# A change to a kernel

A Trainium2 kernel in raw Bass. Each change is traced through the code before it is run; then its result is given, and at the end why.

## The inputs

The reference program's inputs, by name, type and shape:

~~~text
L0_attn_X: float32 [8, 256, 256]
L0_attn_Wq: float32 [256, 256]
L0_attn_bq: float32 [256]
L0_attn_Wk: float32 [256, 256]
L0_attn_bk: float32 [256]
L0_attn_Wv: float32 [256, 256]
L0_attn_bv: float32 [256]
L0_attn_Wo: float32 [256, 256]
L0_attn_bo: float32 [256]
L0_ffn_gate_w: float32 [14, 256]
L0_ffn_cls_w: float32 [14, 256]
L0_ffn_extra_scale: float32 [14]
L0_ffn_extra_bias: float32 [14]
L0_ffn_wg: float32 [14, 176, 256]
L0_ffn_wu: float32 [14, 176, 256]
L0_ffn_wd: float32 [14, 256, 176]
L0_ffn_sg: float32 [352, 256]
L0_ffn_su: float32 [352, 256]
L0_ffn_sd: float32 [256, 352]
L0_c: float32 [8, 256]
L0_wmod: float32 [256, 1536]
~~~

## The kernel

This version passes the check below. Parts that the changes do not touch are left out, as marked.

~~~python
from contextlib import ExitStack
import concourse.bass as bass
import concourse.mybir as mybir
import numpy as np
F32, F32R, I32, U32 = mybir.dt.float32, mybir.dt.float32r, mybir.dt.int32, mybir.dt.uint32
ACT = mybir.ActivationFunctionType
ALU = mybir.AluOpType
AX = mybir.AxisListType
ds = bass.ds
P = 128
BATCH, SEQ, HID = 8, 256, 256
HEADS, HDIM = 16, 16
T = BATCH * SEQ
TILES = T // P
TPB = SEQ // P
KC = HID // P
# ... lines 17 to 19 left out
BLOCKS = (2 * T + EXPERTS * (P - 1)) // P
# ... lines 21 to 28 left out
PARTS = 3 * HDIM
STACK = PARTS + 2
ROWS_OF = 64
PAIRS = HEADS // 2
# ... lines 33 to 38 stand in the diff
SHARED_ROWS = [P, P, SHARED - 2 * P]
X_CHUNKS = ((0, 2), (2, 4), (4, 8), (8, 16))
X_CHUNK_OF = (0, 1, 2, 2, 3, 3, 3, 3)
def adaln_block(nc, x_d, bqk_d, wq_d, wk_d, wv_d, bv_d, wo_d, bo_d, route_d, escale_d, ebias_d,
                wgu_d, wd_d, sgu_d, sd_d, ct_d, wmod_d, out_d):
    mod_scr = nc.dram_tensor("mod_scr", (BATCH, 4 * HID), F32, kind="Internal").ap()
# ... lines 45 to 50 left out
    def flag(name):
        return ctx.enter_context(nc.semaphore(name))
    with ctx:
        x = sb("x", [P, TILES, HID])
        h2 = sb("h2", [P, TILES, HID])
        ident = sb("ident", [P, P])
        with nc.sbuf_tensor("at_pos", [P, 2 * TILES, P], F32R) as at_pos:
            with nc.sbuf_tensor("in_block", [P, 2 * TILES, BLOCKS + 1], F32R) as in_block:
                pass
        mod3 = sb("mod3", [P, BATCH, 3, HID])
        gates = sb("gates", [P, BATCH, HID])
# ... lines 62 to 68 left out
        lg = sb("lg", [P, TILES, 2 * EXPERTS])
        escale = sb("escale", [P, EXPERTS])
# ... lines 71 to 82 stand in the diff
        siluc = sb1("siluc", [P, KC, BATCH])
        sa = sb1("sa", [P, KC, BATCH])
        ca1 = sb1("ca1", [P, KC, BATCH])
        modr = h2[0:BATCH, 0:6, :].rearrange("b m d -> b (m d)")
        sgn = h2[0:BATCH, 6:8, :]
        minus = h2[0:BATCH, 8:10, :]
        bqk = sb1("bqk", [P, 4])
# ... lines 90 to 92 left out
        hT = [sb1(f"hT{i}", [P, KC, SEQ]) for i in range(2)]
        qk_hi = sb1("qk_hi", [P, 4, SEQ], F32R)
        qk_lo = sb1("qk_lo", [P, 4, SEQ], F32R)
        mx = [sb1(f"mx{i}", [P, TPB, HEADS]) for i in range(2)]
        mrow = sb1("mrow", [HEADS, 2, SEQ], F32R)
        OT = sb1("OT", [P, 4, SEQ])
        rs = sb1("rs", [P, TPB, HEADS])
# ... lines 100 to 105 stand in the diff
        sgT = [sb2(f"sgT{i}", [P, 3, CHUNK]) for i in range(2)]
        sup = [sb2(f"sup{i}", [P, CHUNK]) for i in range(2)]
# ... lines 108 to 126 left out
        before = sb2("before", [P, EXPERTS + 1, EXPERTS])
# ... lines 128 to 147 left out
        picked = wgu[:].rearrange("p k e n -> p (k e n)")[:, 0:TILES * 2 * HID].rearrange("p (c t d) -> p c t d", t=TILES, c=2)
        phase2.close()
# ... lines 150 to 156 stand in the diff
            half = (h2Ta, h2Tb)[tokens.start // (T // 2)]
            return half[:, k, tokens.start % (T // 2):(tokens.stop - 1) % (T // 2) + 1]
# ... lines 159 to 165 left out
        ident_done, neghalf_set = flag("ident_done"), flag("neghalf_set")
        keys_set, vst_set = flag("keys_set"), flag("vst_set")
# ... lines 168 to 174 left out
        ps_mod, ps_cols = flag("ps_mod"), flag("ps_cols")
        mod_raw, floor_step, modr_done, cols_done = flag("mod_raw"), flag("floor_step"), flag("modr_done"), flag("cols_done")
        mod_stored = flag("mod_stored")
        modb_in = [flag(f"modb_in{i}") for i in range(2)]
        z1_done = flag("z1_done")
        psT, psQ, psK, psV = flag("psT"), flag("psQ"), flag("psK"), flag("psV")
        hT_done = flag("hT_done")
        q_hi, q_lo, k_hi, k_lo, v_done = flag("q_hi"), flag("q_lo"), flag("k_hi"), flag("k_lo"), flag("v_done")
        moved_q, moved_k = flag("moved_q"), flag("moved_k")
        psMax, max_done = flag("psMax"), flag("max_done")
        psM, m_hi, m_lo = flag("psM"), flag("m_hi"), flag("m_lo")
        mrow_in = flag("mrow_in")
        psS, exp_done = flag("psS"), flag("exp_done")
        psPV, pv_evac = flag("psPV"), flag("pv_evac")
        psOT, rs_done, on_done = flag("psOT"), flag("rs_done"), flag("on_done")
        psOnT, onT_evac = flag("psOnT"), flag("onT_evac")
        psWo, wo_evac = flag("psWo"), flag("wo_evac")
        ga_done, x1_done = flag("ga_done"), flag("x1_done")
# ... lines 193 to 212 left out
        LAST = BATCH - 1
        def after(eng, done, n):
            if n > 0:
                eng.wait_ge(done, n)
        def move_part(eng, stack, split, i, done):
            for e in range(2):
# ... lines 219 to 224 stand in the diff
            eng.wait_ge(gu_evac, HEAD + 2 * (j + 1))
            if j > 0:
                eng.wait_ge(sg_mul, j)
            eng.tensor_tensor(sgT[c % 2][0:rows, m, :], sgT[c % 2][0:rows, m, :], sup[j % 2][0:rows, :], ALU.mult
                              ).then_inc(sg_mul, 1)
        def blocks(eng, body):
# ... lines 231 to 241 left out
        def _(sp):
# ... lines 243 to 250 left out
            sp.dma_start(wmod[:, :, 0:2 * HID], wmod_src[:, :, 0:2 * HID]).then_inc(wmod_in, 16)
            sp.dma_start(wq[:], wq_d.rearrange("(k p) n -> p k n", p=P)).then_inc(wq_in, 16)
            sp.dma_start(wk[:], wk_d.rearrange("(k p) n -> p k n", p=P)).then_inc(wk_in, 16)
            load_x(1)
            load_x(2)
            for tile, src, n in ((bvb, bv_d, HID), (bob, bo_d, HID), (escale, escale_d, EXPERTS), (ebias, ebias_d, EXPERTS)):
# ... lines 257 to 282 stand in the diff
                             h2[:, b * TPB:(b + 1) * TPB, :]).then_inc(h2_out, 16)
            move_queries(0)
            move_keys(0)
            load_x(3)
# ... lines 287 to 319 stand in the diff
            for b in range(LAST - 1, BATCH):
                store_h2(b)
# ... lines 322 to 339 left out
        def _(pe):
# ... lines 341 to 346 left out
            def modulation_rows(n):
                for k in range(KC):
                    mm = pe.matmul(MOD_ROWS[n][0:BATCH, :], siluc[:, k, :], wmod[:, k, n * 512:n * 512 + 512],
                                   start=(k == 0), stop=(k == KC - 1))
                mm.then_inc(ps_mod, 1)
            def turn_tokens(b, out):
                pe.wait_ge(z1_done, (b + 1) * 2)
                for t in range(TPB):
                    for k in range(KC):
                        mm = pe.transpose(out[:, k * SEQ + t * P:k * SEQ + t * P + P], z1[:, t, k * P:k * P + P], ident[:])
                mm.then_inc(psT, 1)
            def project(b, w, out, c):
                for k in range(KC):
# ... lines 360 to 387 stand in the diff
                    if h == 0:
                        pe.wait_ge(moved_q, MOVED * (b + 1))
                        pe.wait_ge(moved_k, MOVED * (b + 1))
                    after(pe, max_done, b * HEADS + h - 1)
                rows = slice(ROWS_OF * e, ROWS_OF * e + PARTS)
                mm = pe.matmul(SM[e][:, qt * SEQ:(qt + 1) * SEQ], qst[b % STACKS][rows, pair, qt * P:qt * P + P],
                               kst[b % STACKS][rows, pair, :], start=True, stop=True)
                if qt == TPB - 1:
                    mm.then_inc(psMax, 1)
            def max_unit(m):
                max_half(m // HEADS, m % HEADS, 0)
                max_half(m // HEADS, m % HEADS, 1)
# ... lines 400 to 412 stand in the diff
                               qst[b % STACKS][rows, pair, :], start=True, stop=True)
                if kt == TPB - 1:
                    mm.then_inc(psS, 1)
            def weigh(b, g):
                if g == 0:
                    pe.wait_ge(v_done, b + 1)
                if g % 2 == 0:
                    after(pe, pv_evac, 2 * b + g // 2)
                pe.wait_ge(exp_done, b * HEADS + 4 * g + 4)
                for kt in range(TPB):
                    for j in range(4):
                        mm = pe.matmul(PV[32 * j:32 * j + 32, (g % 2) * SEQ:(g % 2 + 1) * SEQ],
                                       vst[b % 3][:, kt, 4 * g + j, :], probs[:, (g % 2) * 4 + j, kt, :],
                                       start=(kt == 0), stop=(kt == TPB - 1))
                mm.then_inc(psPV, 1)
            def turn_output(b):
# ... lines 429 to 435 stand in the diff
                    mm.then_inc(psOT, 1)
            def turn_back(b):
                pe.wait_ge(on_done, (b + 1) * 2)
                for t in range(TPB):
# ... lines 440 to 453 stand in the diff
                    pe.wait_ge(max_done, BATCH * HEADS)
                else:
                    pe.wait_ge(h2T_done, b)
                for k in range(KC):
                    for t in range(TPB):
                        mm = pe.transpose(SM[0][:, k * SEQ + t * P:k * SEQ + t * P + P], h2[:, b * TPB + t, k * P:k * P + P], ident[:])
                mm.then_inc(psT2, 1)
            def router(b):
# ... lines 462 to 464 left out
                after(pe, r_evac, b)
                for t in range(TPB):
                    at = (b * TPB + t) * P
                    for k in range(KC):
# ... lines 469 to 524 stand in the diff
                    m = b * HEADS + h + LEAD
                    if m < BATCH * HEADS:
                        bm, hm = m // HEADS, m % HEADS
# ... lines 528 to 530 left out
                        score_half(b, h, 1)
# ... lines 532 to 568 stand in the diff
                        if h in (13, 15):
                            router(h // 2 - 6)
                    if b == LAST:
                        if h in (0, 3, 7, 12):
                            turn_second((0, 3, 7, 12).index(h) + 2)
# ... lines 574 to 576 left out
            def gate_up(j, sides=(0, 1)):
# ... lines 578 to 582 left out
                elif j < 2:
                    pe.wait_ge((exp_done, pv_evac)[j], BATCH * (HEADS, 2)[j])
                    pe.wait_ge(on_done, 2 * (BATCH - 1 + j))
# ... lines 586 to 606 left out
            pe.wait_ge(sgu_in, 16)
# ... lines 608 to 615 stand in the diff
            gate_up(1)
            turn_second(LAST)
            router(LAST)
# ... lines 619 to 690 left out
        def _(act):
            act.dma_start(x[:, 0:2, :], x_d[0:2 * P, :].rearrange("(t p) d -> p t d", p=P)).then_inc(x_in[0], 16)
            act.dma_start(bqk[:], bqk_d).then_inc(bqk_in, 16)
            act.dma_start(wv[:], wv_d.rearrange("(k p) n -> p k n", p=P)).then_inc(wv_in, 16)
            act.dma_start(wo[:], wo_d.rearrange("(k p) n -> p k n", p=P)).then_inc(wo_in, 16)
            act.wait_ge(ct_in, 16)
            act.activation(esc[:], ct[:], ACT.Exp, scale=-1.0).then_inc(esc_done, 1)
            act.wait_ge(wq_in, 16)
            act.activation(wq[:], wq[:], ACT.Copy, scale=HDIM ** -0.5).then_inc(wq_scaled, 1)
            act.wait_ge(cols_done, 3)
            def modulate(b, turned):
                act.wait_ge(psT, b + 1)
                after(act, psV, b - 1)
                for k in range(KC):
# ... lines 705 to 725 stand in the diff
                if j == 0:
                    after(act, psPV, b * 4 + (g - 1))
                act.activation(probs[:, (g % 2) * 4 + j], ST[h % 2][:], ACT.Exp).then_inc(exp_done, 1)
            def keep_weighed(b, half):
                act.wait_ge(psPV, b * 4 + (2 * half + 2))
                after(act, psOT, b * 2)
                act.activation(OT[:, 2 * half:2 * half + 2, :], PV[:], ACT.Copy).then_inc(pv_evac, 1)
            def keep_turned_output(b):
# ... lines 734 to 769 stand in the diff
                rows = SHARED_ROWS[m]
# ... lines 771 to 776 left out
                act.activation(sup[j % 2][0:rows, :], GATE_UP[j % 2][1][0:rows, :], ACT.Copy).then_inc(gu_evac, 1)
            def keep_down(c):
                for half in range(2):
                    act.wait_ge(ps_dn, HEAD + c * 2 + half + 1)
                    act.activation(zsh[:, c * CT + 2 * half:c * CT + 2 * half + 2, :], DOWN[half][:], ACT.Copy).then_inc(z_evac, 1)
# ... lines 782 to 784 left out
            act.wait_ge(x1_done, BATCH)
# ... lines 786 to 799 left out
            def keep_rows(n, u):
                act.wait_ge(psRows, n + 1)
                act.wait_ge(psGU, HEAD + n - 1)
                act.activation(hbT[u][:], ROWS[u][:, 0:HID], ACT.Copy).then_inc(hbT_done, 1)
# ... lines 804 to 818 left out
        def _(dve):
            for i in range(2):
                dve.memset(kst[i][:].bitcast(F32), 1.0).then_inc(keys_set, 1)
            def statistics(b):
                tiles = range(b * TPB, (b + 1) * TPB)
                dve.wait_ge(x_in[X_CHUNK_OF[b]], 16)
                for t in tiles:
                    dve.bn_stats(stats[:, t, :], x[:, t, :]).then_inc(stat_step, 1)
                dve.wait_ge(stat_step, 4 * b + 2)
                for t in tiles:
                    dve.bn_aggr(mv[:, t, :], stats[:, t, :]).then_inc(stat_step, 1)
# ... lines 830 to 832 left out
            dve.tensor_scalar(esc[:], esc[:], 1.0, None, ALU.add).then_inc(siluc_step, 1)
# ... lines 834 to 837 left out
            def normalise(b):
                dve.wait_ge(rstd_done, b + 1)
                after(dve, psT, b)
                for t in range(TPB):
                    at = b * TPB + t
                    dve.tensor_scalar(z1[:, t, :], x[:, at, :], mv[:, at, 0:1], rstd[:, at:at + 1],
                                      ALU.subtract, ALU.mult).then_inc(z1_done, 1)
            def modulation_columns():
                dve.wait_ge(ps_cols, 1)
                dve.tensor_copy(sa[:].rearrange("p k b -> p (k b)"), C[:, 0:KC * BATCH]).then_inc(cols_done, 1)
                dve.tensor_scalar(ca1[:].rearrange("p k b -> p (k b)"), C[:, KC * BATCH:2 * KC * BATCH], 1.0, None,
                                  ALU.add).then_inc(cols_done, 1)
                dve.wait_ge(bqk_in, 16)
                dve.tensor_scalar(bqk[:, 0:2], bqk[:, 0:2], HDIM ** -0.5, None, ALU.mult).then_inc(cols_done, 1)
            def modulation_rows():
                dve.wait_ge(mod_raw, 3)
                for n, at in enumerate((2 * HID, 5 * HID)):
                    g = modr[:, at:at + HID]
                    dve.tensor_scalar(sgn[:, n, :], g, 0.0, 2.0, ALU.is_ge, ALU.mult).then_inc(floor_step, 1)
                    dve.tensor_scalar(minus[:, n, :], g, -1.0, 0.25, ALU.mult, ALU.max).then_inc(floor_step, 1)
                    dve.wait_ge(floor_step, 3 * n + 2)
                    dve.tensor_tensor(g, g, minus[:, n, :], ALU.max).then_inc(floor_step, 1)
                    dve.wait_ge(floor_step, 3 * n + 3)
                    dve.scalar_tensor_tensor(out=g, in0=sgn[:, n, :], scalar=-1.0, in1=g, op0=ALU.add, op1=ALU.mult
                                             ).then_inc(modr_done, 1)
# ... lines 863 to 878 stand in the diff
                dve.tensor_tensor(vst[b % 3][:, :, :, 0:HDIM], out[:].rearrange("p (t h d) -> p t h d", t=TPB, h=HEADS),
                                  bvb[:].rearrange("p (o h d) -> p o h d", o=1, h=HEADS).to_broadcast((P, TPB, HEADS, HDIM)),
                                  ALU.add).then_inc(v_done, 1)
            def max_unit(m):
                b, h = m // HEADS, m % HEADS
                e, pair = h % 2, h // 2
                if h == 0:
                    after(dve, psM, b - 1)
                dve.wait_ge(psMax, m + 1)
                at = PAIRS * e + pair
                dve.tensor_reduce(mx[b % 2][:, :, at], SM[e][:].rearrange("p (t k) -> p t k", t=TPB),
# ... lines 890 to 897 stand in the diff
                first, last = b * TPB, (b + 1) * TPB
# ... lines 899 to 903 left out
            def normalise2(b):
                dve.wait_ge(rstd2_done, 2 * b + 2)
                for t in range(b * TPB, (b + 1) * TPB):
                    dve.tensor_scalar(h2[:, t, :], x[:, t, :], mv[:, t, 0:1], rstd[:, t:t + 1],
                                      ALU.subtract, ALU.mult).then_inc(z2_done, 1)
            def weighed_by_sum(b):
                for qt, turned in enumerate((C, A)):
                    dve.wait_ge(psOT, b * 2 + (qt + 1))
                    heads = turned[:].rearrange("p (h d) -> p h d", h=HEADS)
                    dve.reciprocal(rs[:, qt, :], heads[:, :, HDIM]).then_inc(rs_done, 1)
                    dve.wait_ge(rs_done, b * 2 + (qt + 1))
                    if qt == 0:
                        after(dve, psOnT, b)
                    dve.tensor_tensor(On[:, qt, :].rearrange("p (h d) -> p h d", h=HEADS), heads[:, :, 0:HDIM],
                                      rs[:, qt, :].rearrange("p (h o) -> p h o", o=1).to_broadcast((P, HEADS, HDIM)),
                                      ALU.mult).then_inc(on_done, 1)
            def keep_attention(b):
                dve.wait_ge(psWo, b + 1)
# ... lines 922 to 925 left out
            def residual(b):
                dve.wait_ge(modb_in[b % 2], (b // 2 + 1) * 32)
                dve.wait_ge(wo_evac, b + 1)
                dve.tensor_tensor(att[:], att[:], mod3[:, b:b + 1, 0, :].to_broadcast((P, TPB, HID)), ALU.mult).then_inc(ga_done, 1)
                dve.wait_ge(ga_done, b + 1)
                tiles = x[:, b * TPB:(b + 1) * TPB, :]
                dve.tensor_tensor(tiles, att[:], tiles, ALU.add).then_inc(x1_done, 1)
            def modulate2(b):
# ... lines 934 to 936 left out
                dve.tensor_tensor(tiles, tiles, mod3[:, b:b + 1, 2, :].to_broadcast((P, TPB, HID)), ALU.mult).then_inc(h2_step, 1)
                dve.wait_ge(h2_step, b + 1)
                dve.tensor_tensor(tiles, tiles, mod3[:, b:b + 1, 1, :].to_broadcast((P, TPB, HID)), ALU.add).then_inc(h2_done, 1)
            def keep_turned(b):
                dve.wait_ge(psT2, b + 1)
                dve.tensor_copy(h2T(slice(0, KC), slice(b * SEQ, (b + 1) * SEQ)), SM[0][:].rearrange("p (k t) -> p k t", k=KC)).then_inc(h2T_done, 1)
# ... lines 943 to 948 left out
            statistics(1)
            normalise(1)
            dve.memset(kst[2][:].bitcast(F32), 1.0).then_inc(keys_set, 1)
            keep_q_lo(0)
# ... lines 953 to 981 stand in the diff
                    m = b * HEADS + h + LEAD
                    if m < BATCH * HEADS:
# ... lines 984 to 1005 stand in the diff
                        if h in (13, 15):
                            keep_logits(h // 2 - 6)
                    if b == LAST:
                        if h in (1, 3, 8, 12):
                            keep_turned((1, 3, 8, 12).index(h) + 2)
# ... lines 1011 to 1147 left out
            def add(t):
                dve.wait_ge(gated, t + 1)
                dve.tensor_tensor(x[:, t, :], x[:, t, :], picked[:, 1, t, :], ALU.add).then_inc(result_done, 1)
# ... lines 1151 to 1154 left out
            for t in range(TILES):
                dve.wait_ge(weighted, t + 1)
                dve.scalar_tensor_tensor(out=picked[:, 1, t, :], in0=picked[:, 1, t, :], scalar=wsel[:, 1, t:t + 1],
                                         in1=picked[:, 0, t, :], op0=ALU.mult, op1=ALU.add).then_inc(summed, 1)
# ... lines 1159 to 1163 left out
        def _(pool):
            pool.memset(ident[:], 0.0).then_inc(ident_step, 1)
            pool.wait_ge(ident_step, 1)
            pool.affine_select(out=ident[:], in_=ident[:], compare_op=ALU.not_equal, fill=1.0, base=0,
                               pattern=[[-1, P]], channel_multiplier=1).then_inc(ident_done, 1)
            pool.memset(neghalf[:], -0.5).then_inc(neghalf_set, 1)
            def deviation(b):
                pool.wait_ge(stat_step, 4 * (b + 1))
                tiles = slice(b * TPB, (b + 1) * TPB)
                pool.tensor_scalar(rstd[:, tiles], mv[:, tiles, 1], EPS, None, ALU.add).then_inc(rstd_step, 1)
                pool.wait_ge(rstd_step, b + 1)
                pool.tensor_tensor(rstd[:, tiles], rstd[:, tiles], neghalf[:, tiles], ALU.pow).then_inc(rstd_done, 1)
            def normalise(b):
                pool.wait_ge(rstd_done, b + 1)
                pool.wait_ge(psT, b)
                for t in range(b * TPB, (b + 1) * TPB):
                    pool.tensor_scalar(z1[:, t % TPB, :], x[:, t, :], mv[:, t, 0:1], rstd[:, t:t + 1],
                                       ALU.subtract, ALU.mult).then_inc(z1_done, 1)
            for i in range(3):
                pool.memset(vst[i][:], 1.0).then_inc(vst_set, 1)
            pool.wait_ge(neghalf_set, 1)
# ... lines 1185 to 1190 stand in the diff
                pool.tensor_tensor(att[:], att[:], mod3[:, b:b + 1, 0, :].to_broadcast((P, TPB, HID)), ALU.mult
                                   ).then_inc(ga_done, 1)
                pool.wait_ge(ga_done, b + 1)
                tiles = x[:, b * TPB:(b + 1) * TPB, :]
                pool.tensor_tensor(tiles, att[:], tiles, ALU.add).then_inc(x1_done, 1)
            def deviation2(b):
                tiles = slice(b * TPB, (b + 1) * TPB)
                pool.wait_ge(stat2_step, 4 * (b + 1))
                pool.tensor_scalar(rstd[:, tiles], mv[:, tiles, 1], EPS, None, ALU.add).then_inc(rstd2_done, 1)
                pool.wait_ge(rstd2_done, 2 * b + 1)
                pool.tensor_tensor(rstd[:, tiles], rstd[:, tiles], neghalf[:, tiles], ALU.pow).then_inc(rstd2_done, 1)
            def normalise2(b):
                pool.wait_ge(rstd2_done, 2 * b + 2)
                for t in range(b * TPB, (b + 1) * TPB):
                    pool.tensor_scalar(h2[:, t, :], x[:, t, :], mv[:, t, 0:1], rstd[:, t:t + 1],
                                       ALU.subtract, ALU.mult).then_inc(z2_done, 1)
# ... lines 1207 to 1226 left out
            pool.wait_ge(psWo, BATCH)
# ... lines 1228 to 1294 left out
~~~

## The check

Each version is built for the chip and then run in the instruction-level simulator with its race detector on. The run must end, and the outputs must be finite and agree with the reference within bounds. A version can fail by a data race, a semaphore race, a deadlock, NaN or inf, wrong values, a read of memory that it has not written, or a refusal by the build. The simulator fills memory that was never written with NaN and refuses most reads of bytes that still belong to an earlier tile.

## Change 1, to the kernel above

~~~diff
--- before.py
+++ after.py
@@ -33,6 +33,8 @@
 STACKS = 4
 LEAD = 23
 MOVED = 6 * 16
+WARM_UP = 28
+MOD_STEPS = (4, 6, 10)
 EPS = 1e-5
 HEAD = 4
 ROUTED = 6
@@ -71,12 +73,14 @@
         ebias = sb("ebias", [P, EXPERTS])
         def sb1(name, shape, dt=F32):
             return sb(name, shape, dt, phase1)
-        stacks = [sb1(f"{side}st{i}", [P, PAIRS, SEQ], F32R) for i in range(STACKS) for side in "qk"]
+        stacks = [sb1(f"{side}st{i}", [P, PAIRS, SEQ], F32R) for i in range(STACKS - 1) for side in "qk"]
+        with nc.sbuf_tensor("wmod", [P, KC, 6 * HID], F32) as wmod:
+            pass
+        stacks += [sb1(f"{side}st{STACKS - 1}", [P, PAIRS, SEQ], F32R) for side in "qk"]
         qst, kst = stacks[0::2], stacks[1::2]
         probs = sb1("probs", [P, 8, TPB, SEQ])
         vst = [sb1(f"vst{i}", [P, TPB, HEADS, 32]) for i in range(3)]
         wq, wk, wv, wo = (sb1(n, [P, KC, HID]) for n in ("wq", "wk", "wv", "wo"))
-        wmod = probs[:].rearrange("p j t q -> p (j t q)")[:, 0:KC * 6 * HID].rearrange("p (k n) -> p k n", k=KC)
         ct = sb1("ct", [P, KC, BATCH])
         esc = sb1("esc", [P, KC, BATCH])
         rec = sb1("rec", [P, KC, BATCH])
@@ -100,6 +104,8 @@
         On = sb1("On", [P, TPB, HID])
         OnT = sb1("OnT", [P, KC, SEQ])
         att = sb1("att", [P, TPB, HID])
+        other_hi = OT[:].bitcast(F32R)
+        other_lo = probs[:, 6:8].rearrange("p j t q -> p (j t) q").bitcast(F32R)
         phase1.close()
         def sb2(name, shape, dt=F32):
             return sb(name, shape, dt, phase2)
@@ -150,7 +156,7 @@
         bank = [ctx.enter_context(nc.psum_tensor(f"bank{i}", [P, 512], F32)) for i in range(8)]
         ST, SM, PV = bank[0:2], bank[2:4], bank[4]
         A, B, C = bank[5], bank[6], bank[7]
-        MOD_ROWS = (bank[0], bank[1], bank[4])
+        MOD_ROWS = (A, C, A)
         GATE_UP, DOWN, COUNTS, TABLE = (bank[0:2], bank[4:6]), bank[6:8], bank[2], bank[3]
         ROWS, GU, PROD, OUT = bank[0:2], bank[2:4], bank[4:6], bank[6:8]
         def h2T(k, tokens):
@@ -219,6 +225,12 @@
                 row = ROWS_OF * e + i
                 eng.dma_start(stack[row:row + 3 * HDIM - 2:3].bitcast(F32),
                               split[:, e, :].bitcast(F32)).then_inc(done, 16)
+        def split_of(b):
+            return (other_hi, other_lo) if b == 1 else (qk_hi[:], qk_lo[:])
+        def q_bank(b):
+            return ST[0] if b == 1 else A
+        def k_bank(b):
+            return ST[1] if b == 1 else B
         def gate_times_up(eng, j):
             c, m = j // 3, j % 3
             rows = SHARED_ROWS[m]
@@ -257,26 +269,35 @@
                 sp.dma_start(tile[:], src.rearrange("(o n) -> o n", o=1).to_broadcast((P, n))).then_inc(bias_in, 16)
             def move_queries(b):
                 after(sp, psS, HEADS * (b - STACKS + 1))
+                if b == STACKS - 1:
+                    sp.wait_ge(ps_mod, 3)
+                hi, lo = split_of(b)
                 sp.wait_ge(q_hi, 2 * (b + 1))
                 for i in (1, 2):
-                    move_part(sp, qst[b % STACKS], qk_hi[:, 0:2], i, moved_q)
+                    move_part(sp, qst[b % STACKS], hi[:, 0:2], i, moved_q)
                 sp.wait_ge(q_lo, 2 * (b + 1))
-                move_part(sp, qst[b % STACKS], qk_lo[:, 0:2], 0, moved_q)
+                move_part(sp, qst[b % STACKS], lo[:, 0:2], 0, moved_q)
             def move_keys(b):
                 after(sp, psS, HEADS * (b - STACKS + 1))
                 sp.wait_ge(keys_set, min(b + 1, STACKS))
+                hi, lo = split_of(b)
                 sp.wait_ge(k_hi, 2 * (b + 1))
-                for i in (0, 1):
-                    move_part(sp, kst[b % STACKS], qk_hi[:, 2:4], i, moved_k)
+                if b > 0:
+                    for i in (0, 1):
+                        move_part(sp, kst[b % STACKS], hi[:, 2:4], i, moved_k)
                 sp.wait_ge(k_lo, 2 * (b + 1))
-                move_part(sp, kst[b % STACKS], qk_lo[:, 2:4], 2, moved_k)
+                move_part(sp, kst[b % STACKS], lo[:, 2:4], 2, moved_k)
             def place_maxima(b):
                 for done, part in ((m_hi, 0), (m_lo, 1)):
                     sp.wait_ge(done, b + 1)
-                    for e in range(2):
-                        row = ROWS_OF * e + PARTS + part
-                        sp.dma_start(qst[b % STACKS][row:row + 1].bitcast(F32),
-                                     mrow[PAIRS * e:PAIRS * (e + 1), part, :].bitcast(F32)).then_inc(mrow_in, 16)
+                    sp.dma_start(qst[b % STACKS][PARTS + part:ROWS_OF + PARTS + part + 1:ROWS_OF].bitcast(F32),
+                                 mrow[:, part, :].bitcast(F32)).then_inc(mrow_in, 16)
+            def load_rows(b):
+                after(sp, x1_done, b - 1)
+                sp.dma_start(mod3[:, b:b + 1].rearrange("p b m d -> p (b m d)"), mod_scr[b:b + 1, 0:3 * HID].to_broadcast(
+                    (P, 3 * HID))).then_inc(modb_in[b % 2], 16)
+                sp.dma_start(gates[:, b:b + 1].rearrange("p b d -> p (b d)"), mod_scr[b:b + 1, 3 * HID:4 * HID].to_broadcast(
+                    (P, HID))).then_inc(modb_in[b % 2], 16)
             def store_h2(b):
                 sp.wait_ge(h2_done, b + 1)
                 sp.dma_start(h2_rows[b * SEQ:(b + 1) * SEQ, :].rearrange("(t p) d -> p t d", p=P),
@@ -287,33 +308,31 @@
             sp.dma_start(wmod[:, :, 2 * HID:6 * HID], wmod_src[:, :, 2 * HID:6 * HID]).then_inc(wmod_rows_in, 16)
             move_queries(1)
             move_keys(1)
+            place_maxima(0)
             move_queries(2)
             move_keys(2)
-            place_maxima(0)
             for b in range(BATCH):
                 if b == LAST:
                     sp.wait_ge(psS, HEADS * LAST)
                     sp.dma_start(sgu[:], sgu_d.rearrange("(k p) n -> p k n", p=P)).then_inc(sgu_in, 16)
                     for done in range(LAST - 2):
                         store_h2(done)
+                if 1 <= b and b + 2 < BATCH:
+                    move_queries(b + 2)
                 if b + 3 < BATCH:
                     move_keys(b + 3)
+                if b >= 1:
+                    load_rows(b - 1)
+                if b + 1 < BATCH:
+                    place_maxima(b + 1)
                 if b == 0:
-                    sp.wait_ge(modr_done, 3)
-                    sp.dma_start(mod_scr, modr[:, 2 * HID:6 * HID]).then_inc(mod_stored, 16)
                     sp.dma_start(route_w[:], route_d.rearrange("(k p) n -> p k n", p=P)).then_inc(shared_w_in, 16)
                     for m, rows in enumerate(SHARED_ROWS):
                         sp.dma_start(sd[0:rows, m, :], sd_d[m * P:m * P + rows, :]).then_inc(shared_w_in, 16)
+                    sp.wait_ge(modr_done, 3)
+                    sp.dma_start(mod_scr, modr[:, 2 * HID:6 * HID]).then_inc(mod_stored, 16)
                     sp.wait_ge(mod_stored, 16)
-                after(sp, x1_done, b - 1)
-                sp.dma_start(mod3[:, b:b + 1].rearrange("p b m d -> p (b m d)"), mod_scr[b:b + 1, 0:3 * HID].to_broadcast(
-                    (P, 3 * HID))).then_inc(modb_in[b % 2], 16)
-                sp.dma_start(gates[:, b:b + 1].rearrange("p b d -> p (b d)"), mod_scr[b:b + 1, 3 * HID:4 * HID].to_broadcast(
-                    (P, HID))).then_inc(modb_in[b % 2], 16)
-                if b + 1 < BATCH:
-                    place_maxima(b + 1)
-                if b + 3 < BATCH:
-                    move_queries(b + 3)
+            load_rows(LAST)
             store_h2(LAST - 2)
             sp.wait_ge(x1_done, BATCH)
             sp.dma_start(wgu[:, 0], wgu_d[0:P]).then_inc(ffn_w_in, 16)
@@ -360,28 +379,29 @@
                     mm = pe.matmul(out[:, c * SEQ:(c + 1) * SEQ], w[:, k, c * P:c * P + P], hT[b % 2][:, k, :],
                                    start=(k == 0), stop=(k == KC - 1))
                 return mm
-            def project_q(b, c):
-                if c == 0:
-                    pe.wait_ge(hT_done, (b + 1) * 2)
-                    after(pe, q_lo, 2 * min(b, 2))
-                    if b >= 3:
-                        pe.wait_ge(m_lo, b - 1)
-                mm = project(b, wq, A, c)
-                if c == 1:
-                    mm.then_inc(psQ, 1)
-            def project_k(b, c):
-                if c == 0:
-                    pe.wait_ge(hT_done, (b + 1) * 2)
-                    after(pe, k_lo, 2 * min(b, 2))
-                mm = project(b, wk, B, c)
-                if c == 1:
-                    mm.then_inc(psK, 1)
-            def project_v(b, out, t):
-                for k in range(KC):
-                    mm = pe.matmul(out[:, t * HID:(t + 1) * HID], hT[b % 2][:, k, t * P:t * P + P], wv[:, k, :],
-                                   start=(k == 0), stop=(k == KC - 1))
-                if t == TPB - 1:
-                    mm.then_inc(psV, 1)
+            def project_q(b):
+                pe.wait_ge(hT_done, (b + 1) * 2)
+                if b == 2:
+                    pe.wait_ge(q_lo, 2)
+                if b >= 3:
+                    after(pe, on_done, 2 * (b - 3))
+                    pe.wait_ge(mod_raw, 3)
+                for c in range(2):
+                    mm = project(b, wq, q_bank(b), c)
+                mm.then_inc(psQ, 1)
+            def project_k(b):
+                pe.wait_ge(hT_done, (b + 1) * 2)
+                if b == 2:
+                    pe.wait_ge(k_lo, 2)
+                for c in range(2):
+                    mm = project(b, wk, k_bank(b), c)
+                mm.then_inc(psK, 1)
+            def project_v(b, out):
+                for t in range(TPB):
+                    for k in range(KC):
+                        mm = pe.matmul(out[:, t * HID:(t + 1) * HID], hT[b % 2][:, k, t * P:t * P + P], wv[:, k, :],
+                                       start=(k == 0), stop=(k == KC - 1))
+                mm.then_inc(psV, 1)
             def max_half(b, h, qt):
                 e, pair = h % 2, h // 2
                 if qt == 0:
@@ -400,13 +420,13 @@
             def turn_maxima(b):
                 pe.wait_ge(max_done, (b + 1) * HEADS)
                 for qt in range(TPB):
-                    mm = pe.transpose(A[0:HEADS, qt * P:(qt + 1) * P], mx[b % 2][:, qt, :], ident[:])
+                    mm = pe.transpose(C[0:HEADS, qt * P:(qt + 1) * P], mx[b % 2][:, qt, :], ident[:])
                 mm.then_inc(psM, 1)
             def score_half(b, h, kt):
                 e, pair = h % 2, h // 2
                 if kt == 0:
                     if h == 0:
-                        pe.wait_ge(mrow_in, 64 * (b + 1))
+                        pe.wait_ge(mrow_in, 32 * (b + 1))
                     after(pe, exp_done, b * HEADS + h - 1)
                 rows = slice(ROWS_OF * e, ROWS_OF * e + STACK)
                 mm = pe.matmul(ST[e][:, kt * SEQ:(kt + 1) * SEQ], kst[b % STACKS][rows, pair, kt * P:kt * P + P],
@@ -429,7 +449,7 @@
                 pe.wait_ge(pv_evac, (b + 1) * 2)
                 after(pe, wo_evac, b)
                 pe.wait_ge(m_lo, min(b + 2, BATCH))
-                after(pe, q_lo, 2 * min(b + 4, BATCH))
+                pe.wait_ge(q_lo, 2 * min(b + 4, BATCH))
                 for qt, out in enumerate((C, A)):
                     for g in range(4):
                         mm = pe.transpose(out[:, g * P:(g + 1) * P], OT[:, g, qt * P:qt * P + P], ident[:])
@@ -440,14 +460,14 @@
                     for k in range(KC):
                         mm = pe.transpose(C[:, k * SEQ + t * P:k * SEQ + t * P + P], On[:, t, k * P:k * P + P], ident[:])
                 mm.then_inc(psOnT, 1)
-            def project_out(b, t):
-                if t == 0:
-                    pe.wait_ge(onT_evac, b + 1)
-                for k in range(KC):
-                    mm = pe.matmul(C[:, t * HID:(t + 1) * HID], OnT[:, k, t * P:t * P + P], wo[:, k, :],
-                                   start=(k == 0), stop=(k == KC - 1))
-                if t == TPB - 1:
-                    mm.then_inc(psWo, 1)
+            def project_out(b):
+                pe.wait_ge(onT_evac, b + 1)
+                pe.wait_ge(m_lo, min(b + 2, BATCH))
+                for t in range(TPB):
+                    for k in range(KC):
+                        mm = pe.matmul(C[:, t * HID:(t + 1) * HID], OnT[:, k, t * P:t * P + P], wo[:, k, :],
+                                       start=(k == 0), stop=(k == KC - 1))
+                mm.then_inc(psWo, 1)
             def turn_second(b):
                 pe.wait_ge(h2_done, b + 1)
                 if b == 0:
@@ -469,56 +489,41 @@
                         mm = pe.matmul(SM[1][:, t * 2 * EXPERTS:(t + 1) * 2 * EXPERTS], h2T(k, slice(at, at + P)),
                                        route_w[:, k, :], start=(k == 0), stop=(k == KC - 1))
                 mm.then_inc(ps_r, 1)
+            pe.wait_ge(ident_done, 1)
+            for _ in range(WARM_UP):
+                pe.transpose(A[:, 0:P], ident[:], ident[:])
             pe.wait_ge(siluc_step, 3)
             pe.wait_ge(wmod_in, 16)
             modulation_columns()
-            pe.wait_ge(ident_done, 1)
             turn_tokens(0, B)
             pe.wait_ge(wq_scaled, 1)
-            for c in range(2):
-                project_q(0, c)
+            project_q(0)
             pe.wait_ge(wk_in, 16)
-            for c in range(2):
-                project_k(0, c)
+            project_k(0)
             pe.wait_ge(cols_done, 3)
             turn_tokens(1, C)
-            pe.wait_ge(hT_done, 4)
             pe.wait_ge(wv_in, 16)
-            for t in range(2):
-                project_v(0, C, t)
-            for c in range(2):
-                project_q(1, c)
-            for c in range(2):
-                project_k(1, c)
-            pe.wait_ge(v_done, 1)
+            project_v(0, PV)
+            project_q(1)
+            project_k(1)
             turn_tokens(2, C)
             max_unit(0)
             max_unit(1)
             pe.wait_ge(hT_done, 6)
-            for t in range(2):
-                project_v(1, C, t)
-            max_unit(2)
-            max_unit(3)
-            for c in range(2):
-                project_q(2, c)
-            max_unit(4)
-            max_unit(5)
-            for c in range(2):
-                project_k(2, c)
-            max_unit(6)
-            max_unit(7)
+            project_v(1, C)
+            for m in range(2, HEADS):
+                max_unit(m)
+            pe.wait_ge(v_done, 2)
+            turn_maxima(0)
+            project_q(2)
+            max_unit(16)
+            max_unit(17)
+            project_k(2)
+            for m in range(18, LEAD):
+                max_unit(m)
+            pe.wait_ge(q_lo, 4)
+            pe.wait_ge(k_lo, 4)
             pe.wait_ge(wmod_rows_in, 16)
-            for n in range(3):
-                modulation_rows(n)
-                max_unit(8 + 2 * n)
-                max_unit(9 + 2 * n)
-            max_unit(14)
-            max_unit(15)
-            pe.wait_ge(q_lo, 6)
-            turn_maxima(0)
-            for m in range(HEADS, LEAD):
-                max_unit(m)
-            pe.wait_ge(mod_raw, 3)
             pe.wait_ge(wo_in, 16)
             for b in range(BATCH):
                 for h in range(HEADS):
@@ -532,37 +537,42 @@
                     else:
                         score_half(b, h, 0)
                         score_half(b, h, 1)
+                    if h == 0 and b >= 1:
+                        weigh(b - 1, 3)
                     if h == 0 and b + 3 < BATCH:
-                        if b >= 1:
-                            pe.wait_ge(v_done, b + 2)
-                        else:
-                            pe.wait_ge(k_lo, 6)
+                        pe.wait_ge(k_lo, 6)
+                        after(pe, v_done, b + 2 if b >= 1 else 0)
                         turn_tokens(b + 3, B)
-                    if h == 1 and b >= 1:
-                        weigh(b - 1, 3)
-                    if h in (2, 3) and b + 3 < BATCH:
-                        project_k(b + 3, h - 2)
+                    if h == 2 and b + 3 < BATCH:
+                        project_k(b + 3)
                     if h == 4 and b >= 1:
                         turn_output(b - 1)
+                    if h in MOD_STEPS and b == 0:
+                        n = MOD_STEPS.index(h)
+                        pe.wait_ge(q_lo, 6)
+                        pe.wait_ge(m_lo, 1)
+                        after(pe, mod_raw, n - 1)
+                        modulation_rows(n)
                     if h == 6:
                         weigh(b, 0)
-                    if h in (7, 8) and b + 2 < BATCH:
-                        if h == 7:
-                            pe.wait_ge(k_lo, 2 * min(b + 4, BATCH))
-                        project_v(b + 2, B, h - 7)
-                    if h == 9 and b >= 1:
+                    if h == 8 and b + 2 < BATCH:
+                        pe.wait_ge(k_lo, 2 * min(b + 4, BATCH))
+                        project_v(b + 2, B)
+                    if h == 8 and b >= 1:
                         turn_back(b - 1)
                     if h == 10 and b + 1 < BATCH:
-                        after(pe, on_done, 2 * b)
+                        after(pe, onT_evac, b)
+                        if b == 0:
+                            pe.wait_ge(mod_raw, 2)
                         turn_maxima(b + 1)
                     if h == 10:
                         weigh(b, 1)
-                    if h in (12, 13) and b + 3 < BATCH:
-                        project_q(b + 3, h - 12)
-                    if b >= 1 and h in ((11, 15) if b < LAST else (10, 11)):
-                        project_out(b - 1, 0 if h == 11 - (b == LAST) else 1)
-                    if h == 14:
+                    if b >= 1 and h == (12 if b < LAST else 10):
+                        project_out(b - 1)
+                    if h == 13:
                         weigh(b, 2)
+                    if h == 15 and b + 3 < BATCH:
+                        project_q(b + 3)
                     if b == LAST - 1:
                         if h in (12, 14):
                             turn_second(h // 2 - 6)
@@ -608,8 +618,7 @@
             turn_output(LAST)
             gate_up(0, sides=(0,))
             turn_back(LAST)
-            project_out(LAST, 0)
-            project_out(LAST, 1)
+            project_out(LAST)
             gate_up(0, sides=(1,))
             turn_second(ROUTED)
             router(ROUTED)
@@ -705,21 +714,21 @@
                     act.activation(hT[b % 2][:, k, :], turned[:, k * SEQ:(k + 1) * SEQ], ACT.Identity,
                                    bias=sa[:, k, b:b + 1], scale=ca1[:, k, b:b + 1]).then_inc(hT_done, 1)
             def keep_q_hi(b):
-                after(act, moved_q, MOVED * b)
+                after(act, moved_q, MOVED * (b if b > 2 else b - 1))
                 act.wait_ge(psQ, b + 1)
                 for c in range(2):
-                    act.activation(qk_hi[:, c, :], A[:, c * SEQ:(c + 1) * SEQ], ACT.Identity,
+                    act.activation(split_of(b)[0][:, c, :], q_bank(b)[:, c * SEQ:(c + 1) * SEQ], ACT.Identity,
                                    bias=bqk[:, c:c + 1]).then_inc(q_hi, 1)
             def keep_k_hi(b):
-                after(act, moved_k, MOVED * b)
+                after(act, moved_k, MOVED * (b if b > 2 else b - 1))
                 act.wait_ge(psK, b + 1)
                 for c in range(2):
-                    act.activation(qk_hi[:, 2 + c, :], B[:, c * SEQ:(c + 1) * SEQ], ACT.Identity,
+                    act.activation(split_of(b)[0][:, 2 + c, :], k_bank(b)[:, c * SEQ:(c + 1) * SEQ], ACT.Identity,
                                    bias=bqk[:, 2 + c:3 + c]).then_inc(k_hi, 1)
             def keep_m_hi(b):
-                after(act, mrow_in, 64 * b)
+                after(act, mrow_in, 32 * b)
                 act.wait_ge(psM, b + 1)
-                act.activation(mrow[:, 0, :], A[0:HEADS, 0:SEQ], ACT.Copy, scale=-1.0).then_inc(m_hi, 1)
+                act.activation(mrow[:, 0, :], C[0:HEADS, 0:SEQ], ACT.Copy, scale=-1.0).then_inc(m_hi, 1)
             def exponential(b, h):
                 g, j = h // 4, h % 4
                 act.wait_ge(psS, b * HEADS + (h + 1))
@@ -734,36 +743,41 @@
                 act.wait_ge(psOnT, b + 1)
                 after(act, psWo, b)
                 act.activation(OnT[:], C[:], ACT.Copy).then_inc(onT_evac, 1)
+            def keep_modulation_row(n):
+                act.wait_ge(ps_mod, n + 1)
+                act.activation(modr[:, n * 512:(n + 1) * 512], MOD_ROWS[n][0:BATCH, :], ACT.Copy).then_inc(mod_raw, 1)
             modulate(0, B)
             keep_q_hi(0)
             keep_k_hi(0)
+            act.wait_ge(keys_set, 1)
+            for i in (0, 1):
+                move_part(act, kst[0], qk_hi[:, 2:4], i, moved_k)
             modulate(1, C)
             keep_q_hi(1)
             keep_k_hi(1)
             modulate(2, C)
+            keep_m_hi(0)
             keep_q_hi(2)
             keep_k_hi(2)
-            for n in range(3):
-                act.wait_ge(ps_mod, n + 1)
-                act.activation(modr[:, n * 512:(n + 1) * 512], MOD_ROWS[n][0:BATCH, :], ACT.Copy).then_inc(mod_raw, 1)
-            keep_m_hi(0)
             for b in range(BATCH):
                 for h in range(HEADS):
                     exponential(b, h)
+                    if h == 0 and 1 <= b and b + 2 < BATCH:
+                        keep_q_hi(b + 2)
+                    if h == 1 and b + 3 < BATCH:
+                        modulate(b + 3, B)
                     if h == 2 and b >= 1:
                         keep_weighed(b - 1, 1)
-                    if h == 1 and b + 3 < BATCH:
-                        modulate(b + 3, B)
-                    if h == 4 and b + 3 < BATCH:
+                    if h == 3 and b + 3 < BATCH:
                         keep_k_hi(b + 3)
-                    if h == 10 and b >= 1:
+                    if b == 0 and h - 1 in MOD_STEPS:
+                        keep_modulation_row(MOD_STEPS.index(h - 1))
+                    if h == 9 and b >= 1:
                         keep_turned_output(b - 1)
                     if h == 11 and b + 1 < BATCH:
                         keep_m_hi(b + 1)
                     if h == 11:
                         keep_weighed(b, 0)
-                    if h == 14 and b + 3 < BATCH:
-                        keep_q_hi(b + 3)
             keep_weighed(LAST, 1)
             def keep_gate_up(j):
                 c, m = j // 3, j % 3
@@ -863,16 +877,16 @@
                 dve.tensor_scalar(modr[:, 4 * HID:5 * HID], modr[:, 4 * HID:5 * HID], 1.0, None, ALU.add).then_inc(modr_done, 1)
             def keep_q_lo(b):
                 dve.wait_ge(q_hi, 2 * (b + 1))
-                after(dve, moved_q, MOVED * b)
+                after(dve, moved_q, MOVED * (b if b > 2 else b - 1))
                 for c in range(2):
-                    dve.scalar_tensor_tensor(out=qk_lo[:, c, :], in0=A[:, c * SEQ:(c + 1) * SEQ], scalar=bqk[:, c:c + 1],
-                                             in1=qk_hi[:, c, :].bitcast(F32), op0=ALU.add, op1=ALU.subtract).then_inc(q_lo, 1)
+                    dve.scalar_tensor_tensor(out=split_of(b)[1][:, c, :], in0=q_bank(b)[:, c * SEQ:(c + 1) * SEQ], scalar=bqk[:, c:c + 1],
+                                             in1=split_of(b)[0][:, c, :].bitcast(F32), op0=ALU.add, op1=ALU.subtract).then_inc(q_lo, 1)
             def keep_k_lo(b):
                 dve.wait_ge(k_hi, 2 * (b + 1))
-                after(dve, moved_k, MOVED * b)
+                after(dve, moved_k, MOVED * (b if b > 2 else b - 1))
                 for c in range(2):
-                    dve.scalar_tensor_tensor(out=qk_lo[:, 2 + c, :], in0=B[:, c * SEQ:(c + 1) * SEQ], scalar=bqk[:, 2 + c:3 + c],
-                                             in1=qk_hi[:, 2 + c, :].bitcast(F32), op0=ALU.add, op1=ALU.subtract).then_inc(k_lo, 1)
+                    dve.scalar_tensor_tensor(out=split_of(b)[1][:, 2 + c, :], in0=k_bank(b)[:, c * SEQ:(c + 1) * SEQ], scalar=bqk[:, 2 + c:3 + c],
+                                             in1=split_of(b)[0][:, 2 + c, :].bitcast(F32), op0=ALU.add, op1=ALU.subtract).then_inc(k_lo, 1)
             def keep_v(b, out):
                 dve.wait_ge(psV, b + 1)
                 after(dve, psPV, 4 * (b - 2))
@@ -890,8 +904,8 @@
                                   AX.X, ALU.max).then_inc(max_done, 1)
             def keep_m_lo(b):
                 dve.wait_ge(m_hi, b + 1)
-                after(dve, mrow_in, 64 * b)
-                dve.scalar_tensor_tensor(out=mrow[:, 1, :], in0=A[0:HEADS, 0:SEQ], scalar=-1.0, in1=mrow[:, 0, :].bitcast(F32),
+                after(dve, mrow_in, 32 * b)
+                dve.scalar_tensor_tensor(out=mrow[:, 1, :], in0=C[0:HEADS, 0:SEQ], scalar=-1.0, in1=mrow[:, 0, :].bitcast(F32),
                                          op0=ALU.mult, op1=ALU.subtract).then_inc(m_lo, 1)
             def statistics2(b):
                 dve.wait_ge(x1_done, b + 1)
@@ -953,29 +967,24 @@
             keep_k_lo(0)
             dve.wait_ge(bias_in, 16 * 4)
             dve.wait_ge(vst_set, 3)
-            keep_v(0, C)
+            keep_v(0, PV)
             statistics(2)
             normalise(2)
-            dve.memset(kst[3][:].bitcast(F32), 1.0).then_inc(keys_set, 1)
             keep_q_lo(1)
             keep_k_lo(1)
+            statistics(3)
             max_unit(0)
             max_unit(1)
             keep_v(1, C)
-            max_unit(2)
-            max_unit(3)
-            max_unit(4)
-            max_unit(5)
-            keep_q_lo(2)
-            max_unit(6)
-            max_unit(7)
-            keep_k_lo(2)
-            statistics(3)
-            statistics(4)
-            for m in range(8, HEADS):
+            for m in range(2, HEADS):
                 max_unit(m)
             keep_m_lo(0)
-            for m in range(HEADS, LEAD):
+            max_unit(16)
+            keep_q_lo(2)
+            max_unit(17)
+            max_unit(18)
+            keep_k_lo(2)
+            for m in range(19, LEAD):
                 max_unit(m)
             for b in range(BATCH):
                 for h in range(HEADS):
@@ -984,22 +993,24 @@
                         max_unit(m)
                     if h == 0 and b >= 2:
                         keep_attention(b - 2)
-                    if h == 9 and b + 2 < BATCH:
-                        keep_v(b + 2, B)
+                    if h == 1 and 1 <= b and b + 2 < BATCH:
+                        keep_q_lo(b + 2)
+                    if h == 1 and b == 0:
+                        statistics(4)
                     if h == 4 and b >= 2:
                         statistics2(b - 2)
                     if h == 5 and b >= 1:
                         weighed_by_sum(b - 1)
-                    if h == 7 and b + 5 < BATCH:
-                        statistics(b + 5)
                     if h == 6 and b + 3 < BATCH:
                         keep_k_lo(b + 3)
+                    if h == 9 and b + 2 < BATCH:
+                        keep_v(b + 2, B)
                     if h == 11 and b + 1 < BATCH:
                         keep_m_lo(b + 1)
-                    if h == 12 and b == 0:
+                    if h == 13 and b == 0:
                         modulation_rows()
-                    if h == 15 and b + 3 < BATCH:
-                        keep_q_lo(b + 3)
+                    if h == 13 and b + 5 < BATCH:
+                        statistics(b + 5)
                     if b == LAST - 1:
                         if h in (12, 14):
                             keep_turned(h // 2 - 6)
@@ -1185,6 +1196,8 @@
             for b in range(4):
                 deviation(b)
             normalise(3)
+            pool.wait_ge(ps_mod, 3)
+            pool.memset(kst[STACKS - 1][:].bitcast(F32), 1.0).then_inc(keys_set, 1)
             def residual(b):
                 pool.wait_ge(modb_in[b % 2], (b // 2 + 1) * 32)
                 pool.wait_ge(wo_evac, b + 1)
~~~

### Trace

1. The hunks in order.
 - Constants: `WARM_UP`, `MOD_STEPS`.
 - `wmod` leaves `probs` and overlays the last stack pair.
 - `other_hi` is over `OT`; `other_lo` is over `probs[:, 6:8]`.
 - `MOD_ROWS` becomes (A, C, A), banks 5 and 7.
 - New helpers `split_of`, `q_bank`, `k_bank`: batch 1 uses the other buffers and ST[0], ST[1].
 - SP: `move_queries`, `move_keys`, one DMA per part in `place_maxima` (`mrow_in` 32 per batch), `load_rows`, a new loop order.
 - PE: whole projections, maxima turned into C, V(0) in PV, warm-up transposes, new slots and waits.
 - ACT: waits on `moved_q` and `moved_k` become `MOVED * (b if b > 2 else b - 1)`; two key parts of batch 0 are issued from ACT; new order.
 - DVE: the same wait change, new order. Pool: the `kst[3]` memset moves here, behind `ps_mod` 3.

2. Does `wmod` fit its overlay? It is 2\*1536\*4 = 12288 B. `qst3` plus `kst3` are 2\*8\*256\*4 = 16384 B. It covers `qst3` and half of `kst3`. The writers of `qst3` come after `sp.wait_ge(ps_mod, 3)`, and the `kst3` memset follows `pool.wait_ge(ps_mod, 3)`. `move_keys(3)` waits `keys_set` 4. The three early memsets are ordered on DVE, and the fourth needs the third modulation product at b=0 h=10, which needs products using `hT` and transitively the setup. The overlay holds.

3. `OT` as `other_hi`: is it overwritten while DMAs of batch 1 read it? `keep_weighed(0, 0)` waits `psPV` 2. PE reaches `weigh(0, 1)` after `max_unit(16)`, whose h=0 half waits `pe.wait_ge(moved_q, MOVED * 2)` and the same for `moved_k`. That chain covers it. `other_lo` lies in `probs` slots 6 and 7, first written by `exponential(0, 6)` behind `psS` 7, after the same PE waits.

4. PSUM banks. ST[0] and ST[1] hold Q(1) and K(1); PE waits `q_lo` 4 and `k_lo` 4 before the first score. V(0) in PV is read by `keep_v(0, PV)`; `turn_maxima(0)` follows `pe.wait_ge(v_done, 2)`, so PV is free for `weigh`. In C, `turn_tokens(1, C)` follows `cols_done` 3; `project_v(1, C)` follows `hT_done` 6. Modulation rows: n=0 in A after `q_lo` 6, n=1 in C after `m_lo` 1, n=2 in A after `mod_raw` 1; `turn_maxima(1)` follows `mod_raw` 2, and `project_q(3)` follows `mod_raw` 3. Each reuse has a wait.

5. Could the new order lock? SP before the loop: `place_maxima(0)` needs `m_lo` 1, which needs maxima 0 to 15 of batch 0, available after moves 0. `keep_q_hi(2)` stands after `keep_m_hi(0)`, and `project_q(2)` after `turn_maxima(0)`. At b=0 `move_keys(3)` needs `k_hi` 8 (ACT h=3) and `keys_set` 4 (after PE h=10). `place_maxima(1)` needs `m_lo` 2 at h=11. At b=1 `move_queries(3)` needs `q_hi` 8, from ACT h=0 after PE's `project_q(3)` at b=0 h=15. The first maximum of batch 3 is m=48, at b=1 h=9. `turn_output(0)` at b=1 h=4 needs `q_lo` 8, given by DVE at h=1. No cycle shows in the middle trip either: at b=3, `move_queries(5)` waits `psS` 32, already reached.

6. `place_maxima`: the destination rows are 48 and 112 for part 0 and 49 and 113 for part 1, each a slice of step 64 on dim 0, with 2\*8\*256 elements against 16\*256 in `mrow`. The counts match, and the old form also paired [1, 8, 256] with [8, 256]. Two DMAs of 16 give 32 per batch, matching `32 * (b + 1)`. The next `m_hi` waits `32 * b`, so batches do not share the count in flight.

7. `moved_k` and `moved_q`: does the same hold? Each batch gives 6 DMAs of 16, 96. Before the change `keep_q_hi(1)` carried `after(act, moved_q, MOVED * 1)` and `keep_k_hi(1)` the like, so no move of batch 1 could start before every move of batch 0 on the same semaphore had landed. Now for b=1 the argument is `MOVED * 0`, and `after` emits no wait for n=0. The DVE halves lose theirs too.

8. Is batch 0 closed in another way before batch 1 is issued? `move_queries(1)` waits `q_hi` 4 and `q_lo` 4 only; its `after(sp, psS, ...)` has a negative count and vanishes. `move_keys(1)` waits `keys_set` 2, `k_hi` 4, `k_lo` 4. Their producers wait on `psQ` 2, `psK` 2 and the hi semaphores. PE's `project_q(1)` waits `hT_done` 4 and `project_k(1)` the same. None depends on `moved_q` or `moved_k`. The first PE wait on those is in `max_unit(0)`, after both projections. The visible SP lines between the moves only issue DMAs; the body of `load_x` is left out, and nothing printed makes it wait for the moves.

9. So up to twelve DMAs can be in flight on `moved_q`, and likewise on `moved_k`. PE then waits `moved_k >= 96` for `max_half(0, 0, 0)`. Example: five key DMAs of batch 0 give 80, one of ACT's is late, and the first of batch 1 gives 16; the wait passes and PE reads unfinished rows of `kst[0]`. ACT's batch-0 key parts and SP's batch-1 parts are even on different queues. Does one queue save `moved_q`? The Trainium skill's DMA page says completion is not FIFO per issuing engine, and that two DMAs in flight sharing a semaphore can meet a wait meant for the first. It does not save it.

10. The same count guards `keep_q_hi(2)` with `MOVED * 1`, before it overwrites `qk_hi` still being read by batch 0. From b=3 the wait is `MOVED * b`, which closes all earlier batches, and batch 2's moves can likewise overlap batch 1's while PE waits for 192. By contrast `modb_in` is split by parity for just such overlap.

11. Weighing: banks, overlays and progress come out ordered. The fault is the shared count of batches 0 and 1, ambiguous at PE's first `moved_q` and `moved_k` waits. A data race on `kst[0]`, `qst[0]` or `qk_hi` is its consequence; the wait itself is met first. The forecast is a semaphore race report.

Verdict before the run: it fails with a semaphore race (chance of passing: 14 in 100).

### Result

The version failed with a data race.

~~~text
RaceCondition: Single-core race (core 0)
READ(qk_hi) without proper synchronization with prior op WRITE(qk_hi) which is Activation instruction #11, but this READ is only synchronized with Activation instructions through #8. The current op is SDMA packets on HWDGE queue of Activation (qActDynamicHW) engines 0,1,2,3,4,5,6,7,8,9,10,11,12,13,14,15 (#4 on engine 0).
Prior Instruction I-3531 : ACT Activation wait:S[psK]>=1 out=[dt.float32r@qk_hi_set+512:[[1024, 128], [1, 256]]] in=[dt.float32@bank6_set:[[512, 128], [1, 256]], dt.float32@bqk_set+2:[[4, 128], [1, 1]], 1, 0] func=ActivationFunctionType.Identity  update:S[k_hi]++1
Current Instruction I-3534 : ACT DMACopy wait:S[keys_set]>=1 out=[dt.float32@kst0_set:[[6144, 16], [256, 8], [1, 256]]] in=[dt.float32@qk_hi_set+512:[[1024, 128], [1, 1], [1, 256]]] queue=qActDynamicHW mode=Copy oob_is_err=True cce_op=AluOpType.bypass single_packet=False ant_dge_precooked=False  update:S[moved_k]+=16
~~~

## Why change 1 failed

Another version passed the same check. Against the failing version (the hunks that bear on the fault; 4 others are left out):

~~~diff
--- before.py
+++ after.py
@@ -186,7 +186,7 @@
         psT, psQ, psK, psV = flag("psT"), flag("psQ"), flag("psK"), flag("psV")
         hT_done = flag("hT_done")
         q_hi, q_lo, k_hi, k_lo, v_done = flag("q_hi"), flag("q_lo"), flag("k_hi"), flag("k_lo"), flag("v_done")
-        moved_q, moved_k = flag("moved_q"), flag("moved_k")
+        moved_q, moved_k = ([flag(f"moved_{side}{i}") for i in range(STACKS)] for side in "qk")
         psMax, max_done = flag("psMax"), flag("max_done")
         psM, m_hi, m_lo = flag("psM"), flag("m_hi"), flag("m_lo")
         mrow_in = flag("mrow_in")
@@ -225,6 +225,11 @@
                 row = ROWS_OF * e + i
                 eng.dma_start(stack[row:row + 3 * HDIM - 2:3].bitcast(F32),
                               split[:, e, :].bitcast(F32)).then_inc(done, 16)
+        def in_stack(eng, moved, b):
+            eng.wait_ge(moved[b % STACKS], MOVED * (b // STACKS + 1))
+        def split_free(eng, moved, b):
+            if b >= 2:
+                in_stack(eng, moved, 0 if b == 2 else b - 1)
         def split_of(b):
             return (other_hi, other_lo) if b == 1 else (qk_hi[:], qk_lo[:])
         def q_bank(b):
@@ -462,7 +467,7 @@
                 mm.then_inc(psOnT, 1)
             def project_out(b):
                 pe.wait_ge(onT_evac, b + 1)
-                pe.wait_ge(m_lo, min(b + 2, BATCH))
+                pe.wait_ge(m_lo, min(b + 3, BATCH))
                 for t in range(TPB):
                     for k in range(KC):
                         mm = pe.matmul(C[:, t * HID:(t + 1) * HID], OnT[:, k, t * P:t * P + P], wo[:, k, :],
@@ -714,13 +719,13 @@
                     act.activation(hT[b % 2][:, k, :], turned[:, k * SEQ:(k + 1) * SEQ], ACT.Identity,
                                    bias=sa[:, k, b:b + 1], scale=ca1[:, k, b:b + 1]).then_inc(hT_done, 1)
             def keep_q_hi(b):
-                after(act, moved_q, MOVED * (b if b > 2 else b - 1))
+                split_free(act, moved_q, b)
                 act.wait_ge(psQ, b + 1)
                 for c in range(2):
                     act.activation(split_of(b)[0][:, c, :], q_bank(b)[:, c * SEQ:(c + 1) * SEQ], ACT.Identity,
                                    bias=bqk[:, c:c + 1]).then_inc(q_hi, 1)
             def keep_k_hi(b):
-                after(act, moved_k, MOVED * (b if b > 2 else b - 1))
+                split_free(act, moved_k, b)
                 act.wait_ge(psK, b + 1)
                 for c in range(2):
                     act.activation(split_of(b)[0][:, 2 + c, :], k_bank(b)[:, c * SEQ:(c + 1) * SEQ], ACT.Identity,
@@ -750,8 +755,9 @@
             keep_q_hi(0)
             keep_k_hi(0)
             act.wait_ge(keys_set, 1)
+            act.wait_ge(k_hi, 2)
             for i in (0, 1):
-                move_part(act, kst[0], qk_hi[:, 2:4], i, moved_k)
+                move_part(act, kst[0], qk_hi[:, 2:4], i, moved_k[0])
             modulate(1, C)
             keep_q_hi(1)
             keep_k_hi(1)
~~~

The new lines on ACT, `act.wait_ge(keys_set, 1)` and then `move_part(act, kst[0], qk_hi[:, 2:4], i, moved_k)`, issue DMAs that read what `keep_k_hi(0)` has just been told to write. Nothing between them waits for `k_hi`.

The message names the pair. I-3531 writes `qk_hi_set+512`, which is slice 2 of the four 256-element slices, and adds one to `k_hi`. I-3534 is the first copy (e = 0), reads that slice and waits only for `keys_set` >= 1. That semaphore counts memsets of `kst`, not writes of `qk_hi`. The old route went through SP behind `sp.wait_ge(k_hi, 2 * (b + 1))`; the new `if b > 0:` leaves that wait on SP and moves the four copies (two `move_part` calls of two DMAs each) to ACT without it.

The deciding rule is from the Trainium skill's PSUM page: the sequencer waits only until earlier engine instructions are dispatched, not completed. The message applies it to ACT's own DMA queue.

The repair is `act.wait_ge(k_hi, 2)`, which covers both slices and is a real cure. On a chip the copy could read unfinished `qk_hi` and put stale keys in `kst[0]`, so the chip is exposed too. Whether a given run loses the race is not run.

The trace in hindsight. Steps 1 and 9 mention the ACT copies, but no step asked who completes `qk_hi[:, 2:4]` before ACT reads it. Program order on ACT was silently taken as enough, although the printed lines show only the `keys_set` wait.

The shared count of steps 7 to 11 is a real hazard by the DMA page. The passing version removes it with one semaphore per stack and `split_free`. This run reported the other pair, and whether the checker would report the count was not run. Step 3 leaned on `moved_q` and `moved_k` reaching 192. Batch 2's query copies can help to fill `moved_q`, as step 10 half admits; its key copies cannot fill `moved_k`, because `project_k(2)` stands behind PE's wait in `max_unit(16)`.

Step 4's "Each reuse has a wait" is false. In loop b, `turn_maxima(b + 1)` fills C at h=10, and `project_out(b - 1)` at h=12 waits `m_lo` only to b+1, while that batch's read makes it b+2. For b from 1 to 6 PE may overwrite C or collide in its bank. The passing version waits `min(b + 3, BATCH)`.

To carry over. When a DMA moves to the queue of the engine that computes its source, check for a wait on the producer's completion semaphore, because the old queue's wait does not move with it. When a PSUM bank gets a new user, recount each wait of the next writer against the newest reader.
